# A change to a kernel

A Trainium2 kernel in Tile. Each change is traced through the code before it is run; then its result is given, and at the end why.

## The inputs

The reference program's inputs, by name, type and shape:

~~~text
x: float32 [32, 128, 32, 32]
L0_conv_weight: float32 [128, 128, 3, 3]
L0_conv_bias: float32 [128]
L1_conv_nin_w: float32 [128, 128]
L1_conv_bn1_g: float32 [128]
L1_conv_bn1_b: float32 [128]
L1_conv_bn1_m: float32 [128]
L1_conv_bn1_v: float32 [128]
L1_conv_in_proj_w: float32 [512, 128]
L1_conv_conv_w: float32 [256, 4]
L1_conv_conv_b: float32 [256]
L1_conv_x_proj_w: float32 [40, 256]
L1_conv_dt_proj_w: float32 [256, 8]
L1_conv_dt_proj_b: float32 [256]
L1_conv_A_log: float32 [256, 16]
L1_conv_D: float32 [256]
L1_conv_out_proj_w: float32 [128, 256]
L1_conv_nin2_w: float32 [128, 128]
L1_conv_bn2_g: float32 [128]
L1_conv_bn2_b: float32 [128]
L1_conv_bn2_m: float32 [128]
L1_conv_bn2_v: float32 [128]
L2_conv_conv1_w: float32 [8, 128]
L2_conv_conv1_b: float32 [8]
L2_conv_bn_g: float32 [8]
L2_conv_bn_b: float32 [8]
L2_conv_bn_m: float32 [8]
L2_conv_bn_v: float32 [8]
L2_conv_convh_w: float32 [128, 8]
L2_conv_convh_b: float32 [128]
L2_conv_convw_w: float32 [128, 8]
L2_conv_convw_b: float32 [128]
L2_conv_mlpx_w1: float32 [128, 128]
L2_conv_mlpx_b1: float32 [128]
L2_conv_mlpx_w2: float32 [128, 128]
L2_conv_mlpx_b2: float32 [128]
L2_conv_mlpy_w1: float32 [128, 128]
L2_conv_mlpy_b1: float32 [128]
L2_conv_mlpy_w2: float32 [128, 128]
L2_conv_mlpy_b2: float32 [128]
L2_conv_adjust_w: float32 [128, 256]
L2_conv_mx_in_w: float32 [512, 128]
L2_conv_mx_conv_w: float32 [256, 1, 4]
L2_conv_mx_conv_b: float32 [256]
L2_conv_mx_xproj_w: float32 [40, 256]
L2_conv_mx_dt_w: float32 [256, 8]
L2_conv_mx_dt_b: float32 [256]
L2_conv_mx_Alog: float32 [256, 16]
L2_conv_mx_D: float32 [256]
L2_conv_mx_out_w: float32 [128, 256]
L2_conv_my_in_w: float32 [512, 128]
L2_conv_my_conv_w: float32 [256, 1, 4]
L2_conv_my_conv_b: float32 [256]
L2_conv_my_xproj_w: float32 [40, 256]
L2_conv_my_dt_w: float32 [256, 8]
L2_conv_my_dt_b: float32 [256]
L2_conv_my_Alog: float32 [256, 16]
L2_conv_my_D: float32 [256]
L2_conv_my_out_w: float32 [128, 256]
L3_conv_pre_w: float32 [4, 128]
L3_conv_pre_b: float32 [4]
L3_conv_q_weights: float32 [2, 4, 3]
L3_conv_post_w: float32 [128, 4]
L3_conv_post_b: float32 [128]
~~~

## The kernel

This version passes the check below. Parts that the changes do not touch are left out, as marked.

~~~python
import math
from contextlib import ExitStack
import ml_dtypes
import numpy as np
import concourse.bacc as bacc
import concourse.bass as bass
import concourse.tile as tile
from concourse import mybir
from concourse.bass_utils import run_bass_kernel_spmd
F32 = mybir.dt.float32
BF16 = mybir.dt.bfloat16
AF = mybir.ActivationFunctionType
# ... lines 13 to 15 left out
P = 128
S = 32
HW = S * S
L = S + 3
DS = 16
DTR = 8
NQ = 4
# ... lines 23 to 34 left out
def constants():
    group = np.kron(np.eye(P // 4), np.full((4, 4), 0.25))
    ident = np.eye(P)
    combos = [(1, a, b, c) for a in (1, -1) for b in (1, -1) for c in (1, -1)]
    turns = np.zeros((NQ, 16))
    offset = np.zeros((16, 1))
# ... lines 41 to 44 left out
        offset[t] = 0.25 * (t // 8)
# ... lines 46 to 86 left out
def layout(i):
# ... lines 88 to 90 left out
    out = {
# ... lines 92 to 99 left out
        "c1": g("L2_conv_conv1_w").T,
        "chw": np.stack([g("L2_conv_convh_w").T, g("L2_conv_convw_w").T], axis=1),
        "mlp": np.stack(
            [g(f"L2_conv_mlp{a}_w{j}").T for a in "xy" for j in (1, 2)], axis=1
        ),
        "adj": halves(g("L2_conv_adjust_w").T),
# ... lines 106 to 108 left out
        "post": g("L3_conv_post_w").T,
# ... lines 110 to 112 left out
    for name, args, flips in (
        ("m1", [g("L1_conv_" + k) for k in keys1], (False, True)),
        ("mx", [g("L2_conv_mx_" + k) for k in keys2], (False,)),
        ("my", [g("L2_conv_my_" + k) for k in keys2], (False,)),
    ):
        for k, v in mamba_arrays(*args, flips).items():
            out[f"{name}_{k}"] = v
    return {k: np.ascontiguousarray(v) for k, v in out.items()}
def back(ap):
# ... lines 122 to 128 stand in the diff
        return self.pool.tile(shape, dtype, tag=tag, name=name, bufs=self.BUFS.get(tag, 1))
class Mamba:
    def __init__(self, k, pool, name, variants):
        nc, d = k.nc, k.d
        self.zw = pool.tile([P, variants, 2 * P], F32, name=f"{name}_zw")
        self.xw = pool.tile([P, 2, P], F32, name=f"{name}_xw")
        self.dw = pool.tile([P, 2 * P], F32, name=f"{name}_dw")
        self.ow = pool.tile([P, variants, 2, P], F32, name=f"{name}_ow")
        self.pv = pool.tile([P, 2, 3 + DS], F32, name=f"{name}_pv")
        self.wc = pool.tile([P, variants, 4, 2 * P], F32, name=f"{name}_wc")
        self.na = pool.tile([P, 2, DS], F32, name=f"{name}_na")
# ... lines 140 to 146 stand in the diff
            nc.sync.dma_start(cw, d[f"{name}_cw"][:, t].to_broadcast([P, 2 * P]))
            for v in range(variants):
                nc.vector.tensor_tensor(self.wc[:, v, t], uw[:, v], cw, ALU.mult)
        nc.scalar.activation(self.na, self.pv[:, :, 3:], AF.Exp)
        nc.vector.tensor_scalar(self.na, self.na, -1.0, None, ALU.mult)
        for h in range(2):
            nc.vector.tensor_scalar(self.skip[:, h], k.ident, self.vec(2, h), None, ALU.mult)
    def vec(self, which, h):
        return self.pv[:, h, which : which + 1]
class Stage:
    def __init__(self, run, *, pe=0.0, act=0.0, pool=0.0, dve=0.0, takes=False, gap=1, at=0):
# ... lines 158 to 164 stand in the diff
        self.ch = min(512, T)
        self.chunks = [slice(c, c + self.ch) for c in range(0, T, self.ch)]
    def stages(self, at=0):
        k, m, v, T, ch = self.k, self.m, self.v, self.T, self.ch
        nc = k.nc
        n = len(self.chunks)
        blocks = [(h, c) for h in range(2) for c in range(n)]
        def new(tag, dtype=F32, halves=True):
            return k.work.tile([P, 2, T] if halves else [P, T], dtype, tag=tag, name=tag)
        def project(h, c, part):
            def run():
                if (h, c, part) == (0, 0, 0):
                    self.uc = new("uc")
                if part == 0:
                    self.ps = k.mm(ch)
                    k.open += 1
                ps = self.ps
                for j in (2 * part, 2 * part + 1):
                    nc.tensor.matmul(
                        self.view(ps), m.wc[:, v, j, h * P : (h + 1) * P], self.taps(j, c),
                        start=(j == 0), stop=(j == 3),
                    )
# ... lines 187 to 195 stand in the diff
        def small(c):
            def run():
                cs = self.chunks[c]
                ps = k.mm(ch)
                if c == 0:
                    self.dbl = new("dbl", halves=False)
                for h in range(2):
                    nc.tensor.matmul(ps, m.xw[:, h], self.uc[:, h, cs], start=(h == 0), stop=(h == 1))
                k.later(lambda: nc.scalar.copy(self.dbl[:, cs], ps))
            return run
        def keep():
            self.rows = k.dram.tile([DS, T], F32, tag="rows", name="rows")
            nc.sync.dma_start(self.rows, self.dbl[:DS])
        def split0():
            self.parts = new("parts", BF16, halves=False)
            nc.gpsimd.tensor_copy(self.parts, self.dbl)
            self.w = new("sp_w")
            self.rest = self.w[:, 0]
        def split1():
            nc.gpsimd.tensor_tensor(self.rest[64:], self.dbl[64:], self.parts[64:], ALU.subtract)
        def split2():
            nc.gpsimd.tensor_copy(self.parts[64:], self.rest[64:])
        def split3():
            nc.gpsimd.tensor_tensor(self.rest[96:], self.rest[96:], self.parts[96:], ALU.subtract)
        def split4():
            nc.gpsimd.tensor_copy(self.parts[96:], self.rest[96:])
        def rate(h):
            def run():
                if h == 0:
                    self.dt, self.du, self.r = new("dt"), new("du"), new("sp_r")
                for c, cs in enumerate(self.chunks):
                    at = 32 * (2 * h + c)
                    ps = k.mm(ch)
                    nc.tensor.matmul(
                        ps, m.dw[at : at + 32, h * P : (h + 1) * P], self.dbl[at : at + 32, cs],
                        start=True, stop=True,
                    )
                    k.later(parted(h, cs, ps))
            return run
        def parted(h, cs, ps):
            def run():
                nc.scalar.activation(self.du[:, h, cs], ps, AF.Abs, bias=m.vec(1, h))
# ... lines 238 to 245 stand in the diff
                w = self.w[:, h]
                nc.scalar.activation(w, self.du[:, h], AF.Identity, bias=k.one)
                nc.scalar.activation(w, w, AF.Identity, bias=k.less)
            return run
        def total(what, h):
            out, a, b, op = {
                "lost": ("w", "w", "du", ALU.subtract), "rest": ("r", "r", "w", ALU.subtract),
                "dt": ("dt", "dt", "r", ALU.add), "du": ("du", "dt", "uc", ALU.mult),
            }[what]
            def run():
                o, a_, b_ = (getattr(self, t)[:, h] for t in (out, a, b))
                nc.gpsimd.tensor_tensor(o, a_, b_, op)
            return run
        def totals(what):
            return [Stage(total(what, h), pool=2.3) for h in range(2)]
        taken = [
            Stage(project(h, c, part), pe=1.75, act=0.7 + 2.6 * part * c, takes=part == 0, at=at - 14)
            for h, c in blocks for part in range(2)
        ]
        small_ = [Stage(small(c), pe=1.75, act=0.6, takes=True, gap=1 if c else 3) for c in range(n)]
        return [
            *taken, *small_, Stage(keep, gap=2), Stage(split0, pool=1.1),
            Stage(rate(0), pe=1.2, act=2.8, takes=True, at=at + 1),
# ... lines 269 to 275 stand in the diff
        nc = k.nc
        def gate(h, c):
            def run():
                if h == 0 and c == 0:
                    self.sz = k.work.tile([P, 2, T], F32, tag="sz", name="sz")
                cs = self.chunks[c]
                ps = k.mm(self.ch)
                nc.tensor.matmul(
                    self.view(ps), m.zw[:, self.v, h * P : (h + 1) * P], self.here(c),
# ... lines 285 to 291 stand in the diff
        return [
            Stage(gate(h, c), pe=0.9, act=0.6 + 2.6 * c, takes=True)
            for h in range(2) for c in range(len(self.chunks))
        ]
class Plan:
    RATES = (1.3, 1.9, 1.2, 0.6)
    def __init__(self, k):
        self.k, self.streams = k, []
        self.credit = list(self.RATES)
    def add(self, stages, start, end):
        if stages:
            self.streams.append({"left": list(stages), "last": start - 1, "start": start, "end": end})
    def slot(self, i):
        k = self.k
        self.credit = [min(c + r, 2.0 * r) for c, r in zip(self.credit, self.RATES)]
        def slack(s):
            return (s["end"] - i) / len(s["left"])
        for s in sorted((s for s in self.streams if s["start"] <= i), key=slack):
            stage = s["left"][0]
            if i < max(stage.at, s["last"] + stage.gap):
                continue
            if stage.takes and k.open > 1:
# ... lines 314 to 316 left out
            stage.run()
            self.credit = [c_ - c for c, c_ in zip(stage.cost, self.credit)]
            s["last"] = i
            s["left"].pop(0)
        late = [s for s in self.streams if s["left"] and s["end"] < i]
        assert not late, (i, [(s["start"], s["end"], len(s["left"])) for s in late])
        self.streams = [s for s in self.streams if s["left"]]
    def alone(self):
        k, i = self.k, 10**6
        while self.streams:
            for s in list(self.streams):
                if not k.sticky:
                    k.flush()
                s["left"].pop(0).run()
                if not s["left"]:
                    self.streams.remove(s)
            if not k.sticky:
                k.flush()
# ... lines 335 to 343 stand in the diff
        self.steps = steps
        for i in range(3):
            self.load(i)
        self.decay(0)
        self.decay(1)
        self.spread(0)
        self.input(0)
        for i in range(len(steps)):
            self.decay(i + 2)
            if not k.sticky:
                k.flush()
            self.spread(i + 1)
# ... lines 356 to 366 stand in the diff
        if not self.has(i):
            return
        k, (w, h, n) = self.k, self.steps[i]
        self.cc[i] = t = k.work.tile([P, w.T], F32, tag="cc", name="cc")
        k.nc.sync.dma_start(t, w.rows[n : n + 1].to_broadcast([P, w.T]))
    def decay(self, i):
        if not self.has(i):
# ... lines 374 to 379 stand in the diff
    def spread(self, i):
        if not self.has(i):
# ... lines 382 to 391 stand in the diff
        k.nc.vector.tensor_tensor(t, w.du[:, h], t, ALU.mult)
    def scan(self, i):
        k, (w, h, n) = self.k, self.steps[i]
        way = back if w.reverse else (lambda ap: ap)
        self.hh[i] = t = k.work.tile([P, w.T], F32, tag="hh", name="hh")
        k.nc.vector.tensor_tensor_scan(
            way(t), way(self.da.pop(i)), way(self.bu.pop(i)), 0.0, ALU.mult, ALU.add
        )
    def weigh(self, i):
        k, (w, h, n) = self.k, self.steps[i]
        t = self.hh[i]
        k.nc.gpsimd.tensor_tensor(t, t, self.cc.pop(i), ALU.mult)
    def add(self, i):
        if not self.has(i):
            return
        k, (w, h, n) = self.k, self.steps[i]
        nc, m = k.nc, w.m
        t = self.hh.pop(i)
        if n == 0:
            self.y = []
            for c, cs in enumerate(w.chunks):
                y = k.psy.tile([P, w.ch], F32, tag=f"y{c}", name=f"y{c}")
                self.y.append(y)
                nc.tensor.matmul(y, m.skip[:, h], w.uc[:, h, cs], start=True, stop=False)
                if not w.first:
                    nc.tensor.matmul(y, k.ident, self.carry[:, h, cs], start=False, stop=False)
        for y, cs in zip(self.y, w.chunks):
            nc.tensor.matmul(y, k.ident, t[:, cs], start=False, stop=(n == DS - 1))
        if n < DS - 1:
            return
        if not w.last:
            if h == 0:
                self.carry = k.work.tile([P, 2, w.T], F32, tag="carry", name="carry")
# ... lines 425 to 443 stand in the diff
    def flush(self):
        found, self.waiting, self.sticky = self.waiting, [], False
        for read in found:
            read()
    def group_stats(self, xt, pool, mv=None):
        nc = self.nc
        st = pool.tile([P, 2, 6], F32, tag="gn_st", name="gn_st")
        for j in range(2):
            nc.vector.bn_stats(st[:, j], xt[:, j * 512 : (j + 1) * 512])
        ag = pool.tile([P, 2], F32, tag="gn_ag", name="gn_ag")
        nc.vector.bn_aggr(ag, st.rearrange("p a b -> p (a b)"))
        if mv is None:
            mv = pool.tile([P, 2], F32, tag="gn_mv", name="gn_mv")
        ps = self.mm()
# ... lines 458 to 461 left out
        nc.vector.scalar_tensor_tensor(dv, dv, dv, ag[:, 1:2], ALU.mult, ALU.add)
        ps = self.mm()
        nc.tensor.matmul(ps[:, 0:1], self.group, dv, start=True, stop=True)
        nc.scalar.activation(dv, ps[:, 0:1], AF.Sqrt, bias=self.eps)
# ... lines 466 to 469 left out
    def fold_bn(self, pool, name, g, b, m, v, rows, extra=None):
# ... lines 471 to 473 left out
        nc.scalar.activation(sc, v, AF.Sqrt, bias=self.eps[:rows])
# ... lines 475 to 483 left out
    def stats_stages(self, xt, pool, mv):
        nc = self.nc
        t = {}
        def sums():
            st = pool.tile([P, 2, 6], F32, tag="gn_st", name="gn_st")
# ... lines 489 to 494 left out
            nc.tensor.matmul(t["ps"][:, 0:1], self.group, t["ag"][:, 0:1], start=True, stop=True)
            self.later(spread)
        def spread():
            nc.vector.tensor_copy(mv()[:, 0:1], t["ps"][:, 0:1])
# ... lines 499 to 504 left out
            nc.tensor.matmul(t["ps"][:, 0:1], self.group, t["dv"], start=True, stop=True)
# ... lines 506 to 509 left out
        return [
            Stage(sums, dve=1.6), Stage(mean, pe=0.3, takes=True, gap=2),
            Stage(variance, pe=0.3, takes=True, gap=3),
        ]
    def run(self):
        tc, nc, d = self.tc, self.nc, self.d
        with ExitStack() as ctx:
            cst = ctx.enter_context(tc.tile_pool(name="cst", bufs=1))
            self.dram = ctx.enter_context(tc.tile_pool(name="dram", bufs=2, space=bass.MemoryType.DRAM))
            cbig = cst.tile([P, 2 * P], F32, name="cbig")
            nc.sync.dma_start(cbig, d["cbig"])
            self.group, self.ident = cbig[:, :P], cbig[:, P:]
            self.sel = cst.tile([P, DS, P], BF16, name="sel")
            nc.sync.dma_start(self.sel, d["sel"])
            self.vecs = cst.tile([P, len(VEC)], F32, name="vecs")
            nc.scalar.dma_start(self.vecs, d["vec"])
            self.eps = cst.tile([P, 1], F32, name="eps")
            nc.vector.memset(self.eps, 1e-5)
            self.one = cst.tile([P, 1], F32, name="one")
            nc.vector.memset(self.one, 1.0)
            self.less = cst.tile([P, 1], F32, name="less")
# ... lines 531 to 537 stand in the diff
                self.psm = scans.enter_context(tc.tile_pool(name="psm", bufs=2, space=PSUM))
                self.psb = scans.enter_context(tc.tile_pool(name="psb", bufs=2, space=PSUM))
# ... lines 540 to 545 stand in the diff
    def vec(self, name):
        i = VI[name]
        return self.vecs[:, i : i + 1]
    def images(self):
        tc, nc, d = self.tc, self.nc, self.d
        with ExitStack() as ctx:
            par = ctx.enter_context(tc.tile_pool(name="par", bufs=1))
            img = ctx.enter_context(tc.tile_pool(name="img", bufs=2))
# ... lines 554 to 558 left out
            bn = [
                self.fold_bn(par, f"bn{j}", *(self.vec(f"L1_conv_bn{j}_{c}") for c in "gbmv"), P)
# ... lines 561 to 570 left out
            def layer0(im):
                hpad = im.hpad
                def load():
                    im.xt = img.tile([P, HW], F32, tag="xt", name="xt")
# ... lines 575 to 577 left out
                    im.mv = img.tile([P, 2], F32, tag="gn_mv", name="gn_mv")
# ... lines 579 to 587 left out
                def conv(c, row):
                    def run():
                        if row == 0:
                            im.ps = self.mm()
                            self.open += 1
                        for jj in range(3):
                            nc.tensor.matmul(
                                im.ps.rearrange("p (h w) -> p h w", w=S), w0[:, 3 * row + jj],
                                xpad[:, 16 * c + row : 16 * c + row + 16, jj : jj + S],
                                start=(row == 0 and jj == 0), stop=(row == 2 and jj == 2),
                            )
                        if row == 2:
                            self.open -= 1
                            self.later(added(c, im.ps))
# ... lines 602 to 607 left out
                def normal():
                    im.g2 = img.tile([P, HW], F32, tag="tmp", name="g2")
                    normalized(im.g2, im.xt)
                def inner(c):
                    def run():
                        ps = self.mm()
                        nc.tensor.matmul(
                            ps, nin[:, 0], im.g2[:, c * 512 : (c + 1) * 512], start=True, stop=True
                        )
                        self.later(
                            lambda: nc.scalar.activation(
                                hpad[:, 3 + c * 512 : 3 + (c + 1) * 512], ps, AF.Relu,
                                bias=bn[0][1], scale=bn[0][0],
                            )
                        )
                    return run
                stats = self.stats_stages(lambda: im.xt, img, lambda: im.mv)
                return [
                    Stage(load), *stats, Stage(pad, act=1.2, gap=2),
                    *(Stage(conv(c, r), pe=2.6, takes=r == 0) for c in range(2) for r in range(3)),
                    *stats, Stage(normal, act=1.2, gap=2),
                    *(Stage(inner(c), pe=0.9, act=0.8, takes=True) for c in range(2)),
                ]
            def way_out(im, w):
                def run(c):
                    def run():
                        cs = slice(c * 512, (c + 1) * 512)
                        if w.v == 0 and c == 0:
                            im.o = img.tile([P, HW], F32, tag="tmp", name="o")
# ... lines 637 to 643 stand in the diff
                        self.later(
                            lambda: nc.vector.scalar_tensor_tensor(
                                into, ps, 0.25, had, ALU.mult, ALU.add
                            )
                        )
                    return run
                return [Stage(run(c), pe=1.75, dve=0.7, takes=True) for c in range(2)]
            def end(im):
                def inner(c):
                    def run():
                        cs = slice(c * 512, (c + 1) * 512)
                        ps = self.mm()
                        nc.tensor.matmul(ps, nin[:, 1], im.o[:, cs], start=True, stop=True)
                        self.later(
                            lambda: nc.scalar.activation(
                                im.o[:, cs], ps, AF.Relu, bias=bn[1][1], scale=bn[1][0]
                            )
                        )
                    return run
                def total():
                    nc.gpsimd.tensor_tensor(im.xt, im.xt, im.o, ALU.add)
                    nc.sync.dma_start(
                        self.x2[im.idx : im.idx + 1].rearrange("a p l -> p (a l)"), im.xt
                    )
                    im.st = img.tile([P, 2 * L + 2], F32, tag="means", name="st")
                    nc.gpsimd.memset(im.st, 0.0)
                def rows():
                    nc.vector.tensor_reduce(
                        im.st[:, 3:L], im.xt.rearrange("p (h w) -> p h w", w=S), AX.X, ALU.add
                    )
                def columns():
                    nc.vector.tensor_reduce(
                        im.st[:, L + 3 : 2 * L], im.xt.rearrange("p (h w) -> p w h", w=S),
                        AX.X, ALU.add,
                    )
                def means():
                    st, mv = im.st, im.st[:, 2 * L :]
# ... lines 681 to 689 stand in the diff
                    Stage(total, pool=2.4, gap=2), Stage(rows, dve=1.3, gap=2),
                    Stage(columns, dve=1.3), *stats, Stage(means, dve=0.5, gap=2),
                ]
            images, ways, plan = [], [], Plan(self)
            for j in range(self.n):
                im = Image()
                im.idx, im.hpad = j, hpads[j % 2]
                images.append(im)
                for v in range(2):
                    for r in range(2):
                        def taps(t, c, hp=im.hpad, r=r):
                            at = (6 - t if r else t) + c * 512
                            return hp[:, at : at + 512]
                        def here(c, hp=im.hpad):
                            return hp[:, 3 + c * 512 : 3 + (c + 1) * 512]
# ... lines 705 to 711 stand in the diff
                plan.add(layer0(images[0]) + ways[0].stages() + ways[1].stages()[:12], 0, 0)
                plan.alone()
                each = Steps.SLOTS
# ... lines 715 to 726 stand in the diff
                        done = 0 if k else 12
                        plan.add(ways[k + 1].stages(at)[done:], at - 14, at + each - 5)
                Steps(self).run(ways, plan)
                plan.add(way_out(images[-1], ways[-1]) + end(images[-1]), 0, 0)
                plan.alone()
    def attention(self, right):
        tc, nc, d = self.tc, self.nc, self.d
        T = self.n * S
        ch = min(512, T)
        per = ch // S
        with ExitStack() as ctx:
            par = ctx.enter_context(tc.tile_pool(name="par2", bufs=1))
            ms = [Mamba(self, par, "mx", 1), Mamba(self, par, "my", 1)]
# ... lines 740 to 750 left out
            self.circuit(right, par)
            view = lambda ps: ps.rearrange("p (n l) -> p n l", l=S)
            chunks = [(c, slice(c * ch, (c + 1) * ch)) for c in range(T // ch)]
            biases = [self.vec("L2_conv_convh_b"), self.vec("L2_conv_convw_b")]
            g8s, ways = [], []
            both8 = self.work.tile([8, 2, T], F32, tag="carry", name="g8")
            for a, m in enumerate(ms):
                def taps(t, c, a=a):
# ... lines 759 to 765 left out
                ways.append(
                    Direction(
                        self, m, 0, taps, lambda c, taps=taps: taps(3, c), view, T, segment=S
                    )
                )
            def maps(a):
                def part(c, cs):
                    def run():
                        ps = self.mm(ch)
                        nc.tensor.matmul(ps, chw[:, a], g8s[a][:, cs], start=True, stop=True)
                        nc.scalar.activation(
                            self.maps[:, c * per : (c + 1) * per, a * S : (a + 1) * S],
                            view(ps), AF.Sigmoid, bias=biases[a],
                        )
                    return run
                return [Stage(part(c, cs), pe=0.9, act=0.7, takes=True) for c, cs in chunks]
            def out(a):
                axis = "xy"[a]
                t = {}
                def gate(c, cs):
                    if c == 0:
                        t[1] = self.work.tile([P, T], F32, tag="dbl", name="t1")
# ... lines 788 to 794 stand in the diff
                        lambda: nc.scalar.activation(t[1][:, cs], ps, AF.Sigmoid, bias=biases[a])
                    )
                def inner(c, cs):
                    if c == 0:
                        t[2] = self.work.tile([P, T], F32, tag="sp_r", name="t2")
                    ps = self.mm(ch)
                    nc.tensor.matmul(ps, mlp[:, 2 * a], t[1][:, cs], start=True, stop=True)
                    self.later(
                        lambda: nc.scalar.activation(
                            t[2][:, cs], ps, AF.Gelu, bias=self.vec(f"L2_conv_mlp{axis}_b1")
                        )
                    )
                def outer(c, cs):
                    ps = self.mm(ch)
                    nc.tensor.matmul(ps, mlp[:, 2 * a + 1], t[2][:, cs], start=True, stop=True)
                    self.later(
                        lambda: nc.scalar.activation(
                            self.maps[:, c * per : (c + 1) * per, (2 + a) * S : (3 + a) * S],
                            view(ps), AF.Identity, bias=self.vec(f"L2_conv_mlp{axis}_b2"),
                        )
                    )
                return [
                    Stage(lambda part=part, c=c, cs=cs: part(c, cs), pe=1.8, act=0.7, takes=True, gap=2 - c)
                    for part in (gate, inner, outer) for c, cs in chunks
                ]
            with tc.manual_schedule():
                each = Steps.SLOTS
                plan = Plan(self)
                ahead = ways[1].stages()
                done = 5 * T // ch
                plan.add(ways[0].stages() + ahead[:done], 0, 0)
                plan.alone()
                for a, w in enumerate(ways):
                    plan.add(w.gates(), a * each + 1, a * each + 14)
                    plan.add(maps(a), a * each + 4, a * each + 28)
                plan.add(ahead[done:], 1, each - 4)
                plan.add(out(0), each + 2, 2 * each - 2)
                Steps(self).run(ways, plan)
                plan.add(out(1), 0, 0)
                plan.alone()
    def sine(self, pool, name, turns, rows, cols):
        nc = self.nc
        k = pool.tile([rows, cols], F32, name=name)
        nc.vector.tensor_scalar(k, turns, MAGIC, None, ALU.add)
        nc.vector.tensor_scalar(k, k, MAGIC, None, ALU.subtract)
        nc.vector.tensor_tensor(turns, turns, k, ALU.subtract)
        nc.scalar.activation(turns, turns, AF.Sin, scale=TWO_PI)
    def circuit(self, keep, pool):
        nc, d = self.nc, self.d
        small = keep.tile([16, 65], F32, name="csmall")
        nc.sync.dma_start(small, d["csmall"])
        signs, offset, start, ez = small[:NQ, 0:16], small[:, 16:17], small[:, 17:33], small[:NQ, 33:65]
# ... lines 847 to 854 left out
        self.wt = keep.tile([P, 16], F32, name="wt")
        ps = self.mm()
# ... lines 857 to 859 left out
        ps = self.mm()
# ... lines 861 to 863 left out
        ps = self.mm()
# ... lines 865 to 875 left out
        sa, sb, st, ca, cb, ct = (ang[:, i] for i in range(6))
        u = pool.tile([16, 6, g], F32, name="u")
        for at, (x, y, neg) in enumerate(
            ((ca, ct, 1), (sa, ct, 1), (sa, ct, -1), (cb, st, 1), (cb, st, -1), (sb, st, 1))
        ):
# ... lines 881 to 891 left out
        for layer in range(2):
            for w in range(NQ):
# ... lines 894 to 898 left out
                for i in range(2):
                    for part in range(2):
                        dst = split(new, part, i)
                        begun = False
                        for j in range(2):
                            re, im, nim = (t[:, gate : gate + 1] for t in mats[i][j])
# ... lines 905 to 928 left out
    def tail(self):
        tc, nc, d = self.tc, self.nc, self.d
        with ExitStack() as ctx:
            par = ctx.enter_context(tc.tile_pool(name="par3", bufs=1))
            img = ctx.enter_context(tc.tile_pool(name="img3", bufs=3))
# ... lines 934 to 938 left out
            rows = lambda t: t.unsqueeze(2).to_broadcast([P, S, S])
# ... lines 940 to 1002 left out
~~~

## The check

Each version is built for the chip and then run in the instruction-level simulator with its race detector on. The run must end, and the outputs must be finite and agree with the reference within bounds. A version can fail by a data race, a semaphore race, a deadlock, NaN or inf, wrong values, a read of memory that it has not written, or a refusal by the build. The simulator fills memory that was never written with NaN and refuses most reads of bytes that still belong to an earlier tile. Tile gives a tile its slot at its first write; tiles of one tag take their slots in the order in which the code first writes them, while other ready work may be reordered; a deadlock over slots is found when the kernel is built. The race detector takes semaphore waits and drains, with what follows from them, as order. Queue order serves between TensorE's matmuls and transposes, except in the row-tile case below; on another engine it does not order a compute instruction's write after an earlier compute instruction's read, whatever the distance. It also counts as data races, when nothing orders them, two engines on one PSUM bank and 32-partition quadrant, reads included; two matmuls from different row tiles of one tiling mode into one bank and quadrant; and two Pool instructions in which different Q7 cores both read or both write the same 16 partitions, the cores being counted from each operand's start partition. A wait on an engine's compute instruction covers its earlier compute instructions. Most reads of SBUF or PSUM bytes last written under another tensor's name are refused, padding included.

## Change 1, to the kernel above

~~~diff
--- before.py
+++ after.py
@@ -122,7 +122,9 @@
     step, count = ap.ap[-1]
     return bass.AP(ap.tensor, ap.offset + step * (count - 1), [*ap.ap[:-1], (-step, count)])
 class Work:
-    BUFS = {"uc": 2, "dt": 2, "du": 2, "parts": 2, "cc": 4, "da": 4, "hh": 3}
+    BUFS = {
+        "uc": 2, "dt": 2, "du": 2, "parts": 2, "cc": 3, "da": 4, "hh": 3, "bt": 2, "but": 2,
+    }
     def __init__(self, pool):
         self.pool = pool
     def tile(self, shape, dtype, tag, name):
@@ -140,7 +142,7 @@
         self.skip = pool.tile([P, 2, P], F32, name=f"{name}_skip")
         for key in ("zw", "xw", "dw", "ow", "pv"):
             nc.scalar.dma_start(getattr(self, key), d[f"{name}_{key}"])
-        uw = k.work.tile([P, variants, 2 * P], F32, name=f"{name}_uw", tag="gated")
+        uw = k.work.tile([P, variants, 2 * P], F32, name=f"{name}_uw", tag="sz")
         nc.sync.dma_start(uw, d[f"{name}_uw"])
         for t in range(4):
             cw = k.work.tile([P, 2 * P], F32, name=f"{name}_cw{t}", tag="cc")
@@ -158,7 +160,9 @@
         self.run, self.cost = run, (pe, act, pool, dve)
         self.takes, self.gap, self.at = takes, gap, at
 class Direction:
-    def __init__(self, k, m, v, taps, here, view, T, *, reverse=False, first=True, last=True, segment=None):
+    def __init__(self, k, m, v, taps, here, view, T, *, reverse=False, first=True, last=True, segment=None,
+                 turned=False):
+        self.turned = turned
         self.k, self.m, self.v, self.T = k, m, v, T
         self.taps, self.here, self.view = taps, here, view
         self.reverse, self.first, self.last, self.segment = reverse, first, last, segment
@@ -187,9 +191,7 @@
                 if part == 1:
                     k.open -= 1
                     k.later(
-                        lambda: nc.scalar.activation(
-                            self.uc[:, h, self.chunks[c]], ps, AF.Silu, bias=m.vec(0, h)
-                        ),
+                        lambda: k.silu(self.uc[:, h, self.chunks[c]], ps, bias=m.vec(0, h)),
                         more=c + 1 < n,
                     )
             return run
@@ -238,8 +240,10 @@
                 nc.scalar.activation(self.r[:, h, cs], ps, AF.Relu, bias=m.vec(1, h))
             return run
         def expo():
+            k.exps()
             nc.scalar.activation(self.du, self.du, AF.Exp, scale=-1.0)
         def log():
+            k.exps()
             nc.scalar.activation(self.dt, self.du, AF.Ln, bias=k.one)
         def rounded(h):
             def run():
@@ -269,7 +273,38 @@
             Stage(split1, pool=2.3), Stage(rate(1), pe=1.2, act=2.8, takes=True),
             Stage(split2, pool=1.1), Stage(expo, act=1.9, gap=2), Stage(split3, pool=2.3),
             Stage(split4, pool=1.1), *(Stage(rounded(h), act=2.2) for h in range(2)),
-            *totals("lost"), Stage(log, act=4.5), *totals("rest"), *totals("dt"), *totals("du"),
+            *totals("lost"), Stage(log, act=1.9), *totals("rest"), *totals("dt"), *totals("du"),
+        ]
+    def turns(self):
+        k = self.k
+        nc, B = k.nc, self.T // P
+        def rows():
+            ps = k.mm()
+            for b in range(B):
+                nc.tensor.matmul(
+                    ps[:, 32 * b : 32 * (b + 1)], self.dbl[32:64, b * P : (b + 1) * P],
+                    k.ident[32:64, 32:64], start=True, stop=True, is_transpose=True,
+                )
+            self.bt = k.work.tile([P, B, 32], F32, tag="bt", name="bt")
+            k.later(
+                lambda: nc.scalar.copy(self.bt.rearrange("p b n -> p (b n)"), ps[:, : 32 * B])
+            )
+        def turn(h, g):
+            def run():
+                if (h, g) == (0, 0):
+                    self.dut = k.work.tile([P, 2, B, P], F32, tag="dut", name="dut")
+                ps = k.mm()
+                for b in range(4):
+                    at = (4 * g + b) * P
+                    nc.tensor.matmul(
+                        ps[:, b * P : (b + 1) * P], self.du[:, h, at : at + P], k.ident,
+                        start=True, stop=True, is_transpose=True,
+                    )
+                into = self.dut[:, h, 4 * g : 4 * g + 4].rearrange("p b d -> p (b d)")
+                k.later(lambda: nc.scalar.copy(into, ps))
+            return run
+        return Stage(rows, pe=0.9, act=0.5, takes=True), [
+            Stage(turn(h, g), pe=0.5, act=0.6, takes=True) for h in range(2) for g in range(B // 4)
         ]
     def gates(self):
         k, m, T = self.k, self.m, self.T
@@ -285,7 +320,7 @@
                     start=True, stop=True,
                 )
                 k.later(
-                    lambda: nc.scalar.activation(self.sz[:, h, cs], ps, AF.Silu),
+                    lambda: k.silu(self.sz[:, h, cs], ps),
                     more=c + 1 < len(self.chunks),
                 )
             return run
@@ -335,9 +370,10 @@
         k.flush()
 class Steps:
     SLOTS = 2 * DS
+    TURNED = range(7, 2 * DS, 3)
     def __init__(self, k):
         self.k = k
-        self.cc, self.da, self.hh, self.bu = {}, {}, {}, {}
+        self.cc, self.da, self.hh, self.bu, self.but = {}, {}, {}, {}, {}
     def run(self, ways, plan):
         k = self.k
         steps = [(w, h, n) for w in ways for h in range(2) for n in range(DS)]
@@ -356,11 +392,14 @@
             self.scan(i)
             self.input(i + 1)
             plan.slot(i)
+            self.scale(i + 3)
             self.weigh(i)
             self.add(i - 1)
             self.load(i + 3)
         self.add(len(steps) - 1)
         k.flush()
+    def turned(self, i):
+        return self.steps[i][0].turned and i % self.SLOTS in self.TURNED
     def has(self, i):
         return 0 <= i < len(self.steps)
     def load(self, i):
@@ -374,6 +413,7 @@
             return
         k, (w, h, n) = self.k, self.steps[i]
         self.da[i] = t = k.work.tile([P, w.T], F32, tag="da", name="da")
+        k.exps()
         k.nc.scalar.activation(t, w.dt[:, h], AF.Exp, scale=w.m.na[:, h, n : n + 1])
         if w.segment:
             k.nc.gpsimd.memset(t[:, 0 :: w.segment], 0.0)
@@ -382,10 +422,25 @@
             return
         k, (w, h, n) = self.k, self.steps[i]
         self.bu[i] = t = k.psb.tile([P, w.T], F32, tag="bu", name="bu")
+        if self.turned(i):
+            but = self.but.pop(i)
+            for b in range(w.T // P):
+                k.nc.tensor.matmul(
+                    t[:, b * P : (b + 1) * P], but[:, b], k.ident,
+                    start=True, stop=True, is_transpose=True,
+                )
+            return
         for cs in w.chunks:
             k.nc.tensor.matmul(t[:, cs], k.sel[:, n], w.parts[:, cs], start=True, stop=True)
+    def scale(self, i):
+        if not self.has(i) or not self.turned(i):
+            return
+        k, (w, h, n) = self.k, self.steps[i]
+        self.but[i] = t = k.work.tile([P, w.T // P, P], F32, tag="but", name="but")
+        for b in range(w.T // P):
+            k.nc.scalar.activation(t[:, b], w.dut[:, h, b], AF.Copy, scale=w.bt[:, b, n : n + 1])
     def input(self, i):
-        if not self.has(i):
+        if not self.has(i) or self.turned(i):
             return
         k, (w, h, n) = self.k, self.steps[i]
         t = self.bu[i]
@@ -425,19 +480,25 @@
             for y, cs in zip(self.y, w.chunks):
                 nc.scalar.copy(self.carry[:, h, cs], y)
         else:
-            if h == 0:
-                w.gated = k.work.tile([P, 2, w.T], F32, tag="gated", name="gated")
             for y, cs in zip(self.y, w.chunks):
-                nc.vector.tensor_tensor(w.gated[:, h, cs], y, w.sz[:, h, cs], ALU.mult)
+                nc.vector.tensor_tensor(w.sz[:, h, cs], y, w.sz[:, h, cs], ALU.mult)
 class Kernel:
     def __init__(self, tc, d, out):
         self.tc, self.nc, self.d, self.out = tc, tc.nc, d, out
         self.n = out.shape[0]
         self.waiting, self.open, self.sticky = [], 0, False
+        self.plain = False
     def mm(self, cols=512):
         if len(self.waiting) + self.open > 1:
             self.flush()
         return self.psm.tile([P, cols], F32, tag="mm", name="mm")
+    def silu(self, *args, **kw):
+        self.nc.scalar.activation(*args, AF.Silu, **kw)
+        self.plain = False
+    def exps(self):
+        if not self.plain:
+            self.nc.scalar.preload_act_table_set("natural_log_exp_and_others")
+        self.plain = True
     def later(self, read, more=False):
         self.waiting.append(read)
         self.sticky = more
@@ -531,7 +592,7 @@
             nc.vector.memset(self.less, -1.0)
             self.power = cst.tile([P, 1], F32, name="power")
             nc.vector.memset(self.power, -0.5)
-            self.means = cst.tile([P, self.n, 2 * L + 2], F32, name="means")
+            self.stats = self.dram.tile([P, self.n, 2 * L + 2], F32, name="stats", bufs=1)
             self.x2 = self.dram.tile([self.n, P, HW], F32, name="x2", bufs=1)
             with ExitStack() as scans:
                 self.work = Work(scans.enter_context(tc.tile_pool(name="work", bufs=1)))
@@ -540,6 +601,8 @@
                 self.psy = scans.enter_context(tc.tile_pool(name="psy", bufs=1, space=PSUM))
                 self.images()
                 right = ctx.enter_context(tc.tile_pool(name="maps", bufs=1, side="right"))
+                self.means = right.tile([P, self.n, 2 * L + 2], F32, name="means")
+                nc.sync.dma_start(self.means, self.stats)
                 self.maps = right.tile([P, self.n, 4 * S], F32, name="maps")
                 self.attention(right)
             self.tail()
@@ -637,7 +700,7 @@
                         ps = self.mm()
                         for h in range(2):
                             nc.tensor.matmul(
-                                ps, m.ow[:, w.v, h], w.gated[:, h, cs], start=(h == 0), stop=(h == 1)
+                                ps, m.ow[:, w.v, h], w.sz[:, h, cs], start=(h == 0), stop=(h == 1)
                             )
                         into = im.o[:, cs]
                         had = into if w.v else im.hpad[:, 3 + c * 512 : 3 + (c + 1) * 512]
@@ -681,9 +744,7 @@
                     both = st[:, : 2 * L].rearrange("p (a l) -> p a l", a=2)[:, :, 3:]
                     nc.vector.tensor_scalar(both, both, 1.0 / S, mv[:, 0:1], ALU.mult, ALU.subtract)
                     nc.vector.tensor_scalar(both, both, mv[:, 1:2], None, ALU.mult)
-                    nc.vector.tensor_copy(
-                        self.means[:, im.idx : im.idx + 1].rearrange("p a b -> p (a b)"), st
-                    )
+                    nc.sync.dma_start(self.stats[:, im.idx], st)
                 stats = self.stats_stages(lambda: im.xt, img, lambda: im.st[:, 2 * L :])
                 return [
                     *(Stage(inner(c), pe=0.9, act=0.8, takes=True, gap=2 - c) for c in range(2)),
@@ -705,7 +766,7 @@
                         ways.append(
                             Direction(
                                 self, m, v, taps, here, lambda ps: ps, HW,
-                                reverse=bool(r), first=r == 0, last=r == 1,
+                                reverse=bool(r), first=r == 0, last=r == 1, turned=True,
                             )
                         )
             with tc.manual_schedule():
@@ -715,12 +776,16 @@
                 for k, w in enumerate(ways):
                     j, q = divmod(k, 4)
                     at = k * each
+                    rows, turns = w.turns()
+                    plan.add([rows], max(at - 16, 0), at + 2)
+                    plan.add(turns, max(at - 3, 0), at + 3)
                     if w.last:
-                        plan.add(w.gates(), at - 12, at + 14)
+                        plan.add(w.gates(), at - 11, at + 14)
                     if q == 2:
-                        plan.add(way_out(images[j], ways[k - 1]), at + 2, at + 20)
+                        plan.add(way_out(images[j], ways[k - 1]), at + 2, at + 14)
                     if q == 0 and j:
-                        plan.add(way_out(images[j - 1], ways[k - 1]) + end(images[j - 1]), at + 2, at + 28)
+                        plan.add(way_out(images[j - 1], ways[k - 1]), at + 2, at + 14)
+                        plan.add(end(images[j - 1]), at + 16, at + 34)
                     if q == 1 and j + 1 < self.n:
                         plan.add(layer0(images[j + 1]), at + 2, at + 48)
                     if k + 1 < len(ways):
@@ -788,7 +853,7 @@
                     ps = self.mm(ch)
                     for h in range(2):
                         nc.tensor.matmul(
-                            ps, ms[a].ow[:, 0, h], ways[a].gated[:, h, cs], start=(h == 0), stop=False
+                            ps, ms[a].ow[:, 0, h], ways[a].sz[:, h, cs], start=(h == 0), stop=False
                         )
                     nc.tensor.matmul(ps, chw[:, a], g8s[a][:, cs], start=False, stop=True)
                     self.later(
~~~

### Trace

1. The diff in order.
 - `BUFS`: `cc` 4 to 3; `bt` and `but` get 2.
 - `Mamba`: `uw` moves from tag `gated` to `sz`.
 - `Direction`: a `turned` flag.
 - Silu calls go through `k.silu`; `k.exps()` precedes Exp and Ln.
 - `log` cost falls; new `turns()` reads `self.dbl` and `self.du`, writes `bt`, `dut` and `mm` PSUM.
 - `Steps`: `TURNED`, `scale(i + 3)`, transposes into `bu`, `input` skipped for turned steps.
 - Gating is done in place in `w.sz`; tag `gated` disappears.
 - `stats` is a DRAM tile; `means` is loaded from it later.
 - Plan windows move; `rows` and `turns` streams are added.
 - Attention reads `ways[a].sz`.

2. `cc` with 3 slots. `load(0..2)` fill three. In iteration i, `weigh(i)` pops cc(i), then `load(i + 3)` writes the next. At i=0 live tiles are 1, 2, 3; at i=50 they are 51, 52, 53. The last reader of cc(i) precedes the write in code, so three slots suffice.

3. `but` with 2 slots. TURNED is 7, 10, ..., 31. `scale(7)` runs at i=4 and `spread(7)` pops it at i=6; `scale(10)` runs at i=7. One tile is live at a time; that closes.

4. Operands of the new transposes. `rows` has a [32,128] stationary operand, a [32,32] identity at the same partitions 32..63, and output [128,32]. Eight blocks fill 256 of 512 columns in one bank, all from one row tile. `turn` writes four 128-column fp32 blocks, exactly one bank. In `spread`, `bu` is [128,1024] fp32, two banks, each 128-column block inside one. ScalarE reads PSUM and writes SBUF, which the Trainium skill's PSUM page permits. Nothing illegal shows in the operands.

5. `dut`, one slot. Step 31 of a way starting at slot `at-32` is global step at-1, scaled at iteration at-4, after `plan.slot(at-4)`. The next way's `turns` start at at-3, so the first write of the next `dut` follows the last read of the old one. `du` of the next way is due at at-5, before that. Step 7 is scaled at at+4, after the deadline at+3. These windows fit.

6. Does `rows` still find its `dbl`? `dbl` is made in `small(c)` by `self.dbl = new("dbl", halves=False)`. Its tag is absent from `BUFS`, and `self.BUFS.get(tag, 1)` gives one slot. So every way's `dbl` must have its last access before the next way's first write.

 First trip: the unchanged line `plan.add(layer0(images[0]) + ways[0].stages() + ways[1].stages()[:12], 0, 0)` followed by `plan.alone()`. With T = HW = 1024, `ch` is 512, there are 2 chunks, and `blocks` has 4 entries. `stages()` returns `taken` (4 × 2 = 8), `small_` (2), `keep`, `split0`. The first 12 are exactly those. So ways[1].dbl is written by `k.later(lambda: nc.scalar.copy(self.dbl[:, cs], ps))` within `alone`.

 Only after `alone` does the loop reach `k = 0`: `rows, turns = w.turns()` and `plan.add([rows], max(at - 16, 0), at + 2)`, which is window 0 to 2. `rows` for ways[0] issues matmuls on `self.dbl[32:64, b * P : (b + 1) * P]`, that is ways[0].dbl, in an early slot of `Steps.run`. `done = 0 if k else 12` confirms that ways[1] has already had its twelve stages.

7. Before the change, readers of ways[0].dbl were `keep`, `split0`, `split1` and `rate`, all in `ways[0].stages()`, ahead of ways[1]'s `small` in code. The new reader lies behind it. ways[1].dbl's first write therefore needs the single slot, which is released only after `rows` of ways[0].

8. Could other ready work let `rows` go first and break the cycle? `rows` takes `ps = k.mm()`, from `psm` with `bufs=2`, tag `mm`. Before it, in code, ways[1]'s `small(0)` and `small(1)` each wrote an `mm` tile. Those two tiles are read only by the ScalarE copies into ways[1].dbl. Neither copy can start, as `dbl` has no slot, so both `mm` slots stay held. Tiles of one tag are first written in code order, so the `mm` tile of `rows` must come after them and needs one of them released. The chain is: copy into ways[1].dbl waits for the release of ways[0].dbl; that waits for `rows`; `rows` waits for an `mm` slot; that waits for the copy. It is a closed cycle on any order.

9. Middle trip for comparison. For way k+1 with the loop's `at`, `rows` opens at at+16, while the following way's `taken` stages open at at+18 and its `small` comes after eight of them. The window's end is at+34, so order depends on credits; lines 314 to 316 are left out. This is possible trouble at most and secondary.

10. In-place `sz`, one slot. In the images, gates of way 3 open at 96-11=85, and `way_out` of way 1 ends by 64+14=78: fine. In attention, `plan.add(w.gates(), a * each + 1, ...)` opens way 1's `sz` at slot 33, while `out(0)` opens at `each + 2` = 34 and reads ways[0].sz. The old separate `gated` tag covered this. With two chunks, both `mm` slots are held by the gates ahead of `out(0)`, a second cycle of the same kind. How many chunks attention has depends on `self.n`.

11. `stats` and `means`. `nc.sync.dma_start(self.stats[:, im.idx], st)` writes all images' columns before `nc.sync.dma_start(self.means, self.stats)`, under the same DRAM tile, so the dependency is tracked. `self.power` and `eps` are untouched. That is closed.

12. Weighing. The `dbl` cycle of steps 6 to 8 is independent of credits and of `self.n`, and is met at the first image. The `sz` cycle of step 10 comes later and is less certain. No stale read should come first, because the release counts the later reader too, so the slot is never handed over. The forecast is a deadlock over slots, found when the kernel is built.

Verdict before the run: it deadlocks (chance of passing: 4 in 100).

### Result

The version deadlocked.

~~~text
DeadlockException: Deadlock detected!
Tile dbl_328 (needed by I-331, InstTensorCopy from kernel.py::206) is waiting for a slot of tag 'dbl' (without tag= or offset=, a tile's tag is its name) of pool 'work' (bufs=1); all of that tag's slots are held by dbl_251.
Tile mm_365 (needed by I-366, InstMatmult from kernel.py::299) is waiting for a slot of tag 'mm' (without tag= or offset=, a tile's tag is its name) of pool 'psm' (bufs=2); all of that tag's slots are held by mm_327, mm_332.
If the tiles on a line above must be live at the same time, raise bufs= for their tag or give some of them another tag.
  line 1064, in kernel: nc = build(arrays)
  line 1059, in build: with tile.TileContext(nc) as tc:
~~~

## Trying a fix

Steps 6 to 8 found this fault: dbl_328 is the copy target of ways[1], dbl_251 the tile that `rows` still reads, and mm_327 and mm_332 block mm_365. Step 9's loose windows allow it again later. Step 10's `sz` ordering is the same slip.

~~~diff
--- before.py
+++ after.py
@@ -274,5 +274,6 @@
             Stage(split2, pool=1.1), Stage(expo, act=1.9, gap=2), Stage(split3, pool=2.3),
             Stage(split4, pool=1.1), *(Stage(rounded(h), act=2.2) for h in range(2)),
-            *totals("lost"), Stage(log, act=1.9), *totals("rest"), *totals("dt"), *totals("du"),
+            *totals("lost"), Stage(log, act=1.9), *totals("rest"),
+            *([self.turns()[0]] if self.turned else []), *totals("dt"), *totals("du"),
         ]
     def turns(self):
@@ -777,7 +778,5 @@
                     j, q = divmod(k, 4)
                     at = k * each
-                    rows, turns = w.turns()
-                    plan.add([rows], max(at - 16, 0), at + 2)
-                    plan.add(turns, max(at - 3, 0), at + 3)
+                    plan.add(w.turns()[1], max(at - 3, 0), at + 3)
                     if w.last:
                         plan.add(w.gates(), at - 11, at + 14)
@@ -890,9 +889,11 @@
                 plan.add(ways[0].stages() + ahead[:done], 0, 0)
                 plan.alone()
+                head, nc_ = out(0), T // ch
                 for a, w in enumerate(ways):
-                    plan.add(w.gates(), a * each + 1, a * each + 14)
+                    before = head[:nc_] if a else []
+                    plan.add(before + w.gates(), a * (each + 1) + 1, a * each + 14)
                     plan.add(maps(a), a * each + 4, a * each + 28)
                 plan.add(ahead[done:], 1, each - 4)
-                plan.add(out(0), each + 2, 2 * each - 2)
+                plan.add(head[nc_:], each + 15, 2 * each - 2)
                 Steps(self).run(ways, plan)
                 plan.add(out(1), 0, 0)
~~~

Each way now issues `rows` within its own stages, due by 32k-5, before the next way's `small` can start at 32k-4; two `bt` slots still suffice and the prefix of twelve is unchanged. In attention the reads of ways[0].sz precede the second way's gates in one stream. No tile is added. The remaining risks are a missed deadline in the plan, the unseen SBUF total, and a hidden fault in the new transposes or table preloads. Chance of passing: 66 in 100.

The patched version was refused by the build.

~~~text
AssertionError: (163, [(144, 162, 1)])
  line 603, in run: self.images()
  line 793, in images: Steps(self).run(ways, plan)
  line 395, in run: plan.slot(i)
  line 358, in slot: assert not late, (i, [(s["start"], s["end"], len(s["left"])) for s in late])
~~~

### A second try, on top of the first

The slot deadlock is gone; a fault that it hid now shows. At slot 163 one stage is left of a stream with window 144 to 162. With `each` 32 that is `plan.add(end(images[j - 1]), at + 16, at + 34)` at k = 4, at = 128. The change gave nine stages this window; their gaps are 2, 1, 2, 2, 1, likely 1, 2, 3 and 2, so the last opens at 159 even with credit always free. Three spare slots are left for credit and `takes`, which `rows` in the ways' stages may have tightened. The repair here is to widen the window. `way_out` ends by at + 14, so at + 15 is safe. A later end would pass slot 162, where `layer0` writes a third image's `xt`, so `layer0` moves by five slots too.

~~~diff
--- before.py
+++ after.py
@@ -785,7 +785,7 @@
                     if q == 0 and j:
                         plan.add(way_out(images[j - 1], ways[k - 1]), at + 2, at + 14)
-                        plan.add(end(images[j - 1]), at + 16, at + 34)
+                        plan.add(end(images[j - 1]), at + 15, at + 38)
                     if q == 1 and j + 1 < self.n:
-                        plan.add(layer0(images[j + 1]), at + 2, at + 48)
+                        plan.add(layer0(images[j + 1]), at + 7, at + 53)
                     if k + 1 < len(ways):
                         done = 0 if k else 12
~~~

The image's closing stages now have slots 143 to 166 for a chain that needs sixteen, which leaves eight spare. `layer0` opens at 167, so no reader of the old `xt` lies behind its next write, and its deadline of 213 stays well before slot 242, where the next image's first way opens. The shifted windows change the credit order, so another stream may miss its end; attention, the SBUF total and the numerics remain unproven. Chance of passing: 60 in 100.

The patched version passed the check.

The run confirms that the plan meets its deadlines and the outputs agree; the patched version was not run on a chip. The patch cures the slot cycle, giving up `rows` as a separate stream. The `sz` hunk was not tested alone.

"slot 242, where the next image's first way opens" is false: `at - 14` at k = 7 gives 210, before the deadline 213. The patch that passed keeps `at + 53`, so its windows alone do not put the end of `layer0` ahead of that way; `at + 49` would end at 209, but it was not run. That there is a third image also rests on `self.n`.

"a fault that it hid now shows" is false as well. The deadlock was raised at `with tile.TileContext(nc) as tc:`, outside `run`, when all slots of the plan had already been traced. Had the assertion in `slot` failed in change 1, it would have stopped the build first. Change 1 met its deadlines, and the first try brought the missed one. How `rows` in the ways' stages used up the three spare slots rests on the credit test in lines 314 to 316, which are left out.

## Why change 1 failed

The deciding rule, from the stated check, is that tiles of one tag are first written in code order. Before the change every reader of a way's `dbl` stood in its own `stages()`, ahead of the next way's first write.

The fault of the first try has its own rule: in `slot`, a stream with stages left after its `end` is late, and the assertion stops the build. Its window must hold the sum of its gaps and the waits for credit and `takes`.

On a chip. The build stops while the instructions are being ordered, so no program exists and nothing reaches a chip.

The trace in hindsight. The forecast was right for the real cause, which steps 6 to 8 decided.

Step 8 leaves out that in slot 0 the stream of `turn(h, g)` has slack 3/4 against 2 for `rows`, so a `turn` tile stands first on tag `mm`. The cycle is the same.

In the patched version the windows close step 9's possible trouble: `rows` of way k is due by 32k-5, and the next way's `small` cannot run before 32k-4. Step 10's `sz` cycle was not run by itself. The patched version excludes it: the part of `out(0)` that reads ways[0].sz precedes the second way's gates in one stream.

The trace did not weigh whether the new window of `end` holds its nine stages. In change 1 it did; it was the first try that overran it.

To carry over. When a change adds a later reader of a tile whose tag has one slot, check whether the next tile of that tag is first written earlier in code order, and whether its blocked writers hold any slot that the reader needs, in PSUM or elsewhere. When it moves a plan window, or moves a stage to another stream, add up the gaps and check what opens before the new deadline.
